# A change to a kernel

A Trainium2 kernel in raw Bass. Each change is traced through the code before it is run; then its result is given, and at the end why.

## The inputs

From the reference program:

~~~python
kernel_name = 'mk_adaln_d1_jaxref_r8_700f6c'
~~~

The reference program's inputs, by name, type and shape:

~~~text
L0_attn_hidden_states: float32 [4, 1024, 128]
L0_attn_Wqkv: float32 [384, 128]
L0_attn_bqkv: float32 [384]
L0_attn_Wd: float32 [128, 128]
L0_attn_bd: float32 [128]
L0_ffn_Wq: float32 [512, 128]
L0_ffn_keys: float32 [4, 128, 2, 64]
L0_ffn_down_embed: float32 [2048, 128]
L0_ffn_up_embed: float32 [2048, 128]
L0_ffn_Wg: float32 [512, 128]
L0_ffn_Wu: float32 [512, 128]
L0_ffn_Wd: float32 [128, 512]
L0_c: float32 [4, 128]
L0_wmod: float32 [128, 768]
~~~

## The kernel

This version passes the check below. Parts that the changes do not touch are left out, as marked.

~~~python
import concourse.bass as bass
from concourse import mybir
from contextlib import ExitStack
F32 = mybir.dt.float32
BF16 = mybir.dt.bfloat16
U32 = mybir.dt.uint32
ALU = mybir.AluOpType
ACT = mybir.ActivationFunctionType
AX = mybir.AxisListType
B, S, D = 4, 1024, 128
P = 128
NI = S // P
H, HD = 16, 8
G2 = H // 2
SCALE = HD ** -0.5
EPS = 1e-5
INTER, RH, NKEY, NEXP, TOPK = 512, 4, 128, 2048, 8
HALF = 64
NB = 32
NC = P // NB
KR = 48
SLOTS = RH * TOPK + 1
BIG = -1.0e30
C_ID, C_MASK, C_BONES = 0, P, 2 * P
C_COS = C_BONES + H
C_SIN = C_COS + S
C_EYE = C_SIN + S
C_DZ = C_EYE + NB * NB
C_IOTA = C_DZ + HD + 1
C_ALL = C_IOTA + TOPK
# ... lines 31 to 36 left out
    hh, d, g2 = row // 64, row // 8 % 8, row % 8
# ... lines 38 to 46 left out
def adaln_block(nc, x, wqkv, bqkv, wd, bd, wq, keys, down, up, wg, wu, wd2, cc, wmod, cst_in, out, STOP=3, dbg=None):
    ctx = ExitStack()
    with ctx:
        def sb(name, shape, dt=F32, at=ctx):
            return at.enter_context(nc.sbuf_tensor(name, shape, dt))
        def sem(name):
            return ctx.enter_context(nc.semaphore(name))
        def dram(name, shape, dt):
            return nc.dram_tensor(name, shape, dt, kind="Internal").ap()
        qs_d = dram("qs_d", [B, 2, KR, G2, S], BF16)
        ks_d = dram("ks_d", [B, 2, KR, G2, S], BF16)
        ed_d = dram("ed_d", [B, P, 2, G2, P], F32)
        rd_d = dram("rd_d", [B * H, P], F32)
        z_d = dram("z_d", [P, 2, NB, NB], F32)
        table = dram("table", [NEXP, 2 * D], F32)
        cst = sb("cst", [P, C_ALL])
        xs = sb("xs", [P, B, NI, D])
        mod = sb("mod", [P, B, 6, D])
# ... lines 65 to 68 left out
        ident = cst[:, C_ID:C_ID + P]
        pb = [ctx.enter_context(nc.psum_tensor(f"pb{i}", [P, 1024], F32)) for i in range(4)]
        names = ("w_in", "tab_in", "c_ready", "wt_ps", "wt_sb", "silu_c", "scb", "mod_ps", "mod_sb", "setup_dve", "pool_c",
                 "bias_ps",
                 "h_ready", "hT_ps", "hT_sb", "var_ready", "sd_ready", "proj", "rope", "parts", "parts_st", "prod_ready",
                 "ld_ps", "ld_sb", "v_ps", "v_sb",
                 "m_ld", "e_ld", "e_done", "rT_sb", "rn_ps", "max_lg", "max_red", "mx_ready", "mT_done", "qm_ready", "e_lg", "exp_done",
                 "av_done", "ed_masked", "ast_ready", "ast2_ready", "r_done", "r_evac", "ed_st", "a_ready",
                 "rd_ready", "rdT_ps", "rdT_sb", "rd_st", "x_ld", "es_ready", "z_ready", "z_st",
                 "vt_ld", "rr_ready", "px_done", "acur", "acc_done",
                 "ac_ready", "at_ps", "at_sb", "y_ps", "h2_ready", "var2", "sd2", "h2T_ps", "h2T_sb", "gu_ps", "sg", "act",
                 "mlp_ps", "q_ps", "q_sb", "sim_ps", "sim_red", "sub_ready", "ex_ready", "idx_ready", "gathered",
                 "dots", "silu_w", "g_free", "out_ready", "out_st", "act_own", "dve", "pool_own", "passed_dve", "passed_pe", "passed_pool")
        s = {n: sem(n) for n in names}
        def link(eng, ins, own, count):
            count[0] += 1
            ins.then_inc(own, 1)
            eng.wait_ge(own, count[0])
        def wait_alone(eng, what, value, passed):
            eng.wait_ge(s[what], value)
            eng.sem_inc(s[passed], 1)
        att = ExitStack()
        v_all = sb("v_all", [P, B, NI, H, HD], at=att)
        ldg = sb("ldg", [P, B, NI, H], at=att)
        km = sb("km", [P, G2, S], BF16, at=att)
        ke = sb("ke", [P, G2, S], BF16, at=att)
        qa = sb("qa", [P, G2, P], BF16, at=att)
        mx = sb("mx", [P, G2, P], BF16, at=att)
        identb = sb("identb", [P, P], BF16, at=att)
        maskb = sb("maskb", [P, P], BF16, at=att)
        prep = ExitStack()
        wnat = sb("wnat", [P, 24, D], at=prep)
        wrow = sb("wrow", [1, 3 * D], at=prep)
# ... lines 102 to 107 left out
        wm = sb("wm", [P, 6 * D], at=prep)
# ... lines 109 to 122 left out
        qm = sb("qm", [P, G2, P], BF16, at=att)
        mraw = sb("mraw", [P, H, 2], at=att)
        mfin = sb("mfin", [P, H], at=att)
        esub = sb("esub", [P, B, H], at=att)
        es = sb("es", [P, B, H], at=att)
        et = sb("et", [P, 2, 8, P], at=att)
        ed = sb("ed", [P, 2, G2, P], at=att)
        ast = sb("ast", [P, NI - 1, H, HD + 1], at=att)
        rsb = sb("rsb", [P, B, H, HD + 1], at=att)
        rdn = sb("rdn", [P, B, H], at=att)
        rn = sb("rn", [P, B, H, HD], at=att)
        rdT = sb("rdT", [B * H, P], at=att)
        xb = sb("xb", [P, 2, NB, NB], at=att)
        rdb = sb("rdb", [P, 2, NB], at=att)
        zb = sb("zb", [P, 2, NB, NB], at=att)
        tb = sb("tb", [P, 2, NB, NB], at=att)
        edb = sb("edb", [P, 2, 2, G2, P], at=att)
        vtb = sb("vtb", [P, 2, H, NB], at=att)
        rts = sb("rts", [P, 4, P], at=att)
        rr = sb("rr", [P, 2, H, HD], at=att)
        acur = sb("acur", [P, 2, H, HD], at=att)
        att.close()
        ffn = ctx
# ... lines 146 to 182 left out
        def chunks_before(i):
            return 4 * sum(2 * (j + 1) for j in range(i))
        def chunk(i, b, n):
            return chunks_before(i) + b * (2 * (i + 1)) + n
        def mcount(i):
            return H * (1 if i < 4 else 2)
        def mlg(i, b, n):
            return 4 * sum(mcount(j) for j in range(i)) + b * mcount(i) + n
        def off(i, b, n):
            return 4 * sum(2 * j for j in range(i)) + b * (2 * i) + n
        def blocks(i, n):
            res = []
            for k in range(4):
                for hh in range(2):
                    g2, j = (4 * n + k, i) if n < 2 else (4 * (n % 2) + k, (n - 2) // 2)
                    res.append((hh * 4 + k, g2, hh, j))
            return res
# ... lines 200 to 202 left out
        pacc = [t.rearrange("p (h d) -> p h d", h=H) for t in (pb[1][:, 512:640], pb[2][:, 0:128])]
        block = ctx.enter_context(nc.Block())
        NSETUP_IN = [0]
        @block.sync
        def _(sp):
            w = s["w_in"]
            def ld(dst, src):
                sp.dma_start(dst, src).then_inc(w, 16)
                NSETUP_IN[0] += 1
            ld(cst[:, :], cst_in)
# ... lines 213 to 230 left out
            with sp.Fori(0, B) as b:
                for qk, dst, order in ((0, qs_d, (0, 0, 1, 1, 0, 2)), (1, ks_d, (0, 1, 0, 1, 2, 0))):
                    sp.wait_ge(s["parts"], 2 * b + qk + 1)
                    for hh in range(2):
                        for r, part in enumerate(order):
                            sp.dma_start(dst[b, hh, r * HD:(r + 1) * HD, :, :].rearrange("d g s -> (d g) s"),
                                         qkp[64 * hh:64 * hh + 64, qk, part, :]).then_inc(s["parts_st"], 16)
            sp.wait_ge(s["parts_st"], 16 * 24 * B)
            if STOP < 2:
                return
            sp.wait_ge(s["pool_c"], 1)
            sp.sem_inc(s["ed_st"], 16)
            def load_max(i, b):
                for hh in range(2):
                    sp.dma_start(km[64 * hh:64 * hh + KR, :, 0:(i + 1) * P], ks_d[b, hh, :, :, 0:(i + 1) * P]).then_inc(s["m_ld"], 16)
                    sp.dma_start(qa[64 * hh:64 * hh + KR, :, :], qs_d[b, hh, :, :, i * P:(i + 1) * P]).then_inc(s["m_ld"], 16)
            def load_exp(i, b):
                for hh in range(2):
                    sp.dma_start(ke[64 * hh:64 * hh + KR, :, 0:(i + 1) * P], ks_d[b, hh, :, :, 0:(i + 1) * P]).then_inc(s["e_ld"], 16)
            def attend_dma(i, b, after):
                step = 4 * i + b
                sp.wait_ge(s["qm_ready"], step + 1)
                if after:
                    load_max(*after)
                sp.wait_ge(s["ed_masked"], step + 1)
                sp.dma_start(ed_d[b], ed[:, :, :, :]).then_inc(s["ed_st"], 16)
                sp.wait_ge(s["e_done"], step + 1)
                if after:
                    load_exp(*after)
            load_max(0, 0)
            load_exp(0, 0)
            for i in range(NI):
                with sp.Fori(0, B - 1) as b:
                    attend_dma(i, b, (i, b + 1))
                attend_dma(i, B - 1, (i + 1, 0) if i < NI - 1 else None)
                sp.wait_ge(s["ed_st"], 64 * (i + 1) + 16)
                sp.wait_ge(s["z_st"], 16 * i) if i else None
                for b in range(B):
                    for c in range(NC):
                        for hh in range(2):
                            sp.dma_start(xb[b * 32 + c * 8:b * 32 + c * 8 + 8, hh, :, :],
                                         ed_d[b, c * NB:(c + 1) * NB, hh, :, c * NB:(c + 1) * NB].rearrange("j g i -> g j i")
                                         ).then_inc(s["x_ld"], 16)
                sp.wait_ge(s["rdT_sb"], i + 1)
                sp.dma_start(rd_d, rdT[:, :]).then_inc(s["rd_st"], 16)
                sp.wait_ge(s["rd_st"], 16 * (i + 1))
                rv = rd_d.rearrange("(b g e) n -> b e g n", b=B, e=2)
                for b in range(B):
                    for c in range(NC):
                        for hh in range(2):
                            sp.dma_start(rdb[b * 32 + c * 8:b * 32 + c * 8 + 8, hh, :], rv[b, hh, :, c * NB:(c + 1) * NB]).then_inc(s["x_ld"], 16)
                sp.wait_ge(s["z_ready"], i + 1)
                sp.dma_start(z_d, zb[:, :, :, :]).then_inc(s["z_st"], 16)
                sp.wait_ge(s["z_st"], 16 * (i + 1))
                zv = z_d.rearrange("(b c g) e k i -> b c e k g i", b=B, c=NC)
                with sp.Fori(0, B // 2) as pair:
                    sp.wait_ge(s["a_ready"], 4 * i + 2 * pair + 1)
                    for m in range(2):
                        b = 2 * pair + m
                        sp.dma_start(edb[:, m, :, :, :], ed_d[b]).then_inc(s["vt_ld"], 16)
                        vv = vtb[:, m, :, :].rearrange("p (g e) i -> p e g i", e=2)
                        for c in range(NC):
                            for hh in range(2):
                                sp.dma_start(vv[c * NB:(c + 1) * NB, hh, :, :], zv[b, c, hh, :, :, :]).then_inc(s["vt_ld"], 16)
            if STOP < 3:
                return
            sp.wait_ge(s["tab_in"], 32)
            sp.wait_ge(s["pool_c"], 2)
            sp.dma_start(gbuf[:, SLOTS - 1, :], table[NEXP - 1:NEXP, :].broadcast_to([P, 2 * D])).then_inc(s["tab_in"], 16)
            with sp.Fori(0, NI) as i:
# ... lines 301 to 303 left out
            sp.wait_ge(s["out_st"], 16 * B * NI)
        @block.gpsimd
        def _(g):
            nc.gpsimd.memset(ones1[:, :], 1.0).then_inc(s["c_ready"], 1)
            nc.gpsimd.memset(km[:, :, :], 1.0).then_inc(s["c_ready"], 1)
            nc.gpsimd.memset(ke[:, :, :], 1.0).then_inc(s["c_ready"], 1)
            nc.gpsimd.memset(qa[:, :, :], 0.0).then_inc(s["c_ready"], 1)
            nc.gpsimd.memset(mx[:, :, :], 0.0).then_inc(s["c_ready"], 1)
            nc.gpsimd.memset(a_all[:, :, :, :, :], 1.0).then_inc(s["c_ready"], 1)
            g.wait_ge(s["c_ready"], 6)
            g.sem_inc(s["pool_c"], 1)
            zero = g.to_reg(0.0)
            last_gathered = g.to_reg(NEXP - 2)
            if STOP < 2:
                return
            for i in range(NI):
                half = (i + 1) // 2
                with g.Fori(0, B) as b:
                    step = 4 * i + b
                    if i:
                        g.wait_ge(s["a_ready"], 4 * i + 1)
                        g.wait_ge(s["av_done"], off(i, b, 0) - 2 * (i - half) + 2)
                        nc.gpsimd.tensor_copy(ast[:, 0:half, :, :], a_all[:, b, 0:half, :, :]).then_inc(s["ast_ready"], 1)
                        if i > half:
                            wait_alone(g, "r_done", step, "passed_pool")
                            nc.gpsimd.tensor_copy(ast[:, half:i, :, :], a_all[:, b, half:i, :, :]).then_inc(s["ast2_ready"], 1)
                    wait_alone(g, "exp_done", chunk(i, b, 1) + 1 + 2, "passed_pool")
                    nc.gpsimd.affine_select(out=ed[:, :, :, :], in_=ed[:, :, :, :], compare_op=ALU.is_ge, fill=zero, base=0,
                                            pattern=[[0, 2], [0, G2], [1, P]], channel_multiplier=-1).then_inc(s["ed_masked"], 1)
            if STOP < 3:
                return
            g.wait_ge(s["a_ready"], 4 * NI + 1)
            nc.gpsimd.memset(gbuf[:, :, :], 0.0).then_inc(s["pool_own"], 1)
            g.wait_ge(s["pool_own"], 1)
            g.sem_inc(s["pool_c"], 1)
            g.wait_ge(s["tab_in"], 48)
            with g.Fori(0, NI) as i:
                g.wait_ge(s["at_ps"], i + 1)
                nc.gpsimd.tensor_copy(ac[:, :, :, :], a_all[:, :, i, :, 0:HD]).then_inc(s["ac_ready"], 1)
                wait_alone(g, "idx_ready", i + 1, "passed_pool")
                for t in range(B):
# ... lines 345 to 350 left out
        def _(a):
# ... lines 352 to 367 left out
            a.sem_inc(s["exp_done"], 2)
            def exps(i, b):
                step = 4 * i + b
                for n in range(2 * (i + 1)):
                    a.wait_ge(s["e_lg"], chunk(i, b, n) + 1)
                    src = pb[1 + n % 2][:, :].rearrange("p (e k i) -> p e k i", e=2, k=4)
                    if n < 2:
                        if n == 0:
                            a.wait_ge(s["ed_st"], 16 * (step + 1))
                        dst = ed[:, :, 4 * n:4 * n + 4, :]
                    else:
                        a.wait_ge(s["av_done"], off(i, b, n - 2) + 1)
                        dst = et[:, n % 2, :, :].rearrange("p (e k) i -> p e k i", e=2)
                    nc.scalar.activation(dst, src, ACT.Exp, scale=SCALE).then_inc(s["exp_done"], 1)
                a.wait_ge(s["r_done"], step + 1)
                nc.scalar.activation(rts[:, :, :].rearrange("p g n -> p (g n)"), pb[3][:, 0:512], ACT.Copy).then_inc(s["rT_sb"], 1)
            for i in range(NI):
                with a.Fori(0, B - 1) as b:
                    exps(i, b)
                a.wait_ge(s["mx_ready"], 4 * (i + 1))
                nc.scalar.activation(es[:, :, :], esub[:, :, :], ACT.Exp, scale=SCALE).then_inc(s["es_ready"], 1)
                exps(i, B - 1)
                with a.Fori(0, B // 2) as pair:
                    for c in range(NC):
                        rows = slice(c * NB, (c + 1) * NB)
                        for m in range(2):
                            n = 8 * (2 * i + pair) + 2 * c + m
                            a.wait_ge(s["px_done"], n + 1)
                            if c == 0:
                                a.wait_ge(s["a_ready"], 4 * i + 2 * pair + 1)
                            nc.scalar.activation(acur[rows, m, :, :], px[m][rows, :, :], ACT.Copy).then_inc(s["acur"], 1)
            if STOP < 3:
                return
# ... lines 401 to 421 left out
        def _(pe):
# ... lines 423 to 431 left out
            pe.wait_ge(s["wt_sb"], 6)
            for b in range(B):
                if b:
                    pe.wait_ge(s["mod_sb"], b)
                mm(pb[0][:, 0:512], scb[:, b, :], wm[:, 0:512], start=True, stop=True)
                mm(pb[0][:, 512:768], scb[:, b, :], wm[:, 512:768], start=True, stop=True).then_inc(s["mod_ps"], 1)
            pe.wait_ge(s["c_ready"], 6)
            pe.wait_ge(s["setup_dve"], 1)
            for n in range(4):
                last = mm(pb[3][:, n:n + 1], brow[0:1, n, :], ones1[0:1, 0:1], start=True, stop=True)
            last.then_inc(s["bias_ps"], 1)
            with pe.Fori(0, B) as b:
                pe.wait_ge(s["h_ready"], b + 1)
# ... lines 445 to 468 left out
            def max_units(i, b):
                n = 0
                for h in range(H):
                    g2, hh = h // 2, h % 2
                    for c0 in range(0, (i + 1) * P, 512):
                        c1 = min(c0 + 512, (i + 1) * P)
                        if n == 0:
                            pe.wait_ge(s["m_ld"], 64 * (4 * i + b + 1))
                        bank = pb[0][:, (n % 2) * 512:(n % 2) * 512 + 512]
                        if n >= 2:
                            pe.wait_ge(s["max_red"], mlg(i, b, n - 1))
                        last = mm(bank[:, 0:c1 - c0], qa[64 * hh:64 * hh + KR, g2, :], km[64 * hh:64 * hh + KR, g2, c0:c1],
                                  start=True, stop=c1 < (i + 1) * P)
                        if c1 == (i + 1) * P:
                            last = mm(bank[:, i * P - c0:i * P - c0 + P], identb[:, :], maskb[:, :], start=False, stop=True)
                        last.then_inc(s["max_lg"], 1)
                        n += 1
                        yield
            def turn_maxima(i, b):
                pe.wait_ge(s["mx_ready"], 4 * i + b + 1)
                for g2 in range(G2):
                    last = mm(pb[0][:, g2 * P:(g2 + 1) * P], mx[:, g2, :], identb[:, :], start=True, stop=True)
                last.then_inc(s["mT_done"], 1)
            def attend(i, b, after):
                step = 4 * i + b
# ... lines 494 to 498 left out
                def multiply(n):
                    if n >= 2:
                        pe.wait_ge(s["exp_done"], chunk(i, b, n) + 3)
                        if n == 2:
                            pe.wait_ge(s["ast_ready"], 4 * (i - 1) + b + 1)
                        if n == 2 + 2 * half:
                            pe.wait_ge(s["ast2_ready"], 4 * (i - 2) + b + 1)
                    elif n == 0:
                        pe.wait_ge(s["ed_masked"], step + 1)
                    for k, g2, hh, j in blocks(i, n):
                        h = 2 * g2 + hh
                        q = h % 4
                        rhs = et[:, n % 2, k, :] if n >= 2 else ed[:, hh, g2, :]
                        lhs = ast[:, j, h, :] if n >= 2 else cst[:, C_DZ:C_DZ + HD + 1]
                        last = mm(rT[32 * q:32 * q + HD + 1, h // 4, :], lhs, rhs, start=q not in started, stop=True, skip_group_check=True)
                        started.add(q)
                    return last
                pe.wait_ge(s["e_ld"], 32 * (step + 1))
                pe.wait_ge(s["qm_ready"], step + 1)
                for n in range(total):
                    pe.wait_ge(s["exp_done"], chunk(i, b, n) + 1)
                    for k, g2, hh, j in blocks(i, n):
                        last = mm(pb[1 + n % 2][:, k * P:(k + 1) * P], ke[64 * hh:64 * hh + KR + 2, g2, j * P:(j + 1) * P],
                                  qm[64 * hh:64 * hh + KR + 2, g2, :], start=True, stop=True)
                    last.then_inc(s["e_lg"], 1)
                    if n == total - 1:
                        pe.wait_ge(s["e_lg"], chunk(i, b, n) + 1)
                        pe.sem_inc(s["e_done"], 1)
                    for _ in range(share):
                        next(units, None)
                    if n >= 3:
                        multiply(n - 1).then_inc(s["av_done"], 1)
                for _ in units:
                    pass
                if total > 2:
                    multiply(total - 1).then_inc(s["av_done"], 1)
                multiply(0)
                last = multiply(1)
                last.then_inc(s["r_done"], 1)
                if after:
                    turn_maxima(*after)
                pe.wait_ge(s["rT_sb"], step + 1)
                if i:
                    pe.wait_ge(s["r_evac"], step)
                for g4 in range(4):
                    last = mm(pb[3][:, 512 + g4 * P:512 + (g4 + 1) * P], rts[:, g4, :], ident, start=True, stop=True)
                last.then_inc(s["rn_ps"], 1)
            for _ in max_units(0, 0):
                pass
            turn_maxima(0, 0)
            for i in range(NI):
                with pe.Fori(0, B - 1) as b:
                    attend(i, b, (i, b + 1))
                attend(i, B - 1, (i + 1, 0) if i < NI - 1 else None)
                pe.wait_ge(s["rd_ready"], i + 1)
                mm(pb[1][0:B * H, 0:P], rdn[:, :, :].rearrange("p b h -> p (b h)"), ident, start=True, stop=True).then_inc(s["rdT_ps"], 1)
                with pe.Fori(0, B // 2) as pair:
                    two = 2 * i + pair
                    pe.wait_ge(s["vt_ld"], 2 * 16 * 9 * (two + 1))
                    for c in range(NC):
                        rows = slice(c * NB, (c + 1) * NB)
                        for m in range(2):
                            wait_alone(pe, "rr_ready", 8 * two + 2 * c + m + 1, "passed_pe")
                            for h in range(H):
                                last = mm(px[m][rows, h, :], vtb[rows, m, h, :], rr[rows, m, h, :], start=True, stop=True, skip_group_check=True)
                            last.then_inc(s["px_done"], 1)
                        if c < NC - 1:
                            for m in range(2):
                                wait_alone(pe, "acur", 8 * two + 2 * c + m + 1, "passed_pe")
                                for h in range(H):
                                    for to in range(c + 1, NC):
                                        last = mm(pacc[m][to * NB:(to + 1) * NB, h, :], edb[rows, m, h % 2, h // 2, to * NB:(to + 1) * NB],
                                                  acur[rows, m, h, :], start=(c == 0 and h == 0), stop=True, skip_group_check=True)
                                last.then_inc(s["acc_done"], 1)
                pe.wait_ge(s["acur"], 16 * (i + 1))
            if STOP < 3:
                return
            pe.sem_inc(s["at_ps"], 1)
            with pe.Fori(0, NI) as i:
# ... lines 578 to 592 left out
                for c in range(4):
                    if c >= 2:
                        pe.wait_ge(s["act"], 4 * i + c - 1)
                    mm(pb[1 + c % 2][:, 0:512], wT[:, 8 + c, :], hx, start=True, stop=True)
                    mm(pb[1 + c % 2][:, 512:1024], wT[:, 12 + c, :], hx, start=True, stop=True).then_inc(s["gu_ps"], 1)
                for c in range(4):
                    if c >= 2:
                        pe.wait_ge(s["q_sb"], 4 * i + c - 1)
                    mm(pb[0][:, (c % 2) * 512:(c % 2) * 512 + 512], wT[:, 4 + c, :], hx, start=True, stop=True).then_inc(s["q_ps"], 1)
                pe.wait_ge(s["act"], 4 * i + 4)
                for t in range(B):
# ... lines 604 to 618 left out
        def _(v):
            V = nc.vector
            n = [0]
            def lk(ins):
                link(v, ins, s["dve"], n)
            def restart():
                v.sem_clear(s["dve"])
                n[0] = 0
            v.wait_ge(s["w_in"], 16 * NSETUP_IN[0])
            v.wait_ge(s["c_ready"], 6)
            V.tensor_copy(identb[:, :], ident)
            lk(V.tensor_copy(maskb[:, :], cst[:, C_MASK:C_MASK + P]))
            v.wait_ge(s["wt_sb"], 1)
            for qk in range(2):
                src = wT[:, qk, :].rearrange("p (g e d) -> p e d g", g=G2, e=2)
                bsrc = wrow[0:1, qk * D:(qk + 1) * D].rearrange("p (g e d) -> p e d g", g=G2, e=2)
# ... lines 635 to 662 left out
            with v.Fori(0, B) as b:
# ... lines 664 to 671 left out
                v.wait_ge(s["dve"], n[0])
                V.tensor_scalar(rs[:, :], mv[:, :, 1], EPS, None, ALU.add).then_inc(s["var_ready"], 1)
                v.wait_ge(s["sd_ready"], b + 1)
                lk(V.reciprocal(rs[:, :], sd[:, :]))
# ... lines 676 to 699 left out
            v.sem_inc(s["a_ready"], 1)
# ... lines 701 to 704 left out
            def maxima(i, b):
                k = 0
                nch = 1 if i < 4 else 2
                for h in range(H):
                    for c in range(nch):
                        w = min(512, (i + 1) * P - 512 * c)
                        v.wait_ge(s["max_lg"], mlg(i, b, k) + 1)
                        V.reduce_max(mraw[:, h, c:c + 1], pb[0][:, (k % 2) * 512:(k % 2) * 512 + w], AX.X).then_inc(s["max_red"], 1)
                        k += 1
                v.wait_ge(s["max_red"], mlg(i, b, k))
                if nch == 2:
                    lk(V.tensor_tensor(mfin[:, :], mraw[:, :, 0], mraw[:, :, 1], ALU.max))
# ... lines 717 to 723 left out
                if i:
                    v.wait_ge(s["es_ready"], i)
                lk(V.tensor_tensor(eb, lb, mrow[:, :, :, KR], ALU.add))
                V.tensor_tensor(eb, eb, mrow[:, :, :, KR + 1], ALU.add).then_inc(s["mx_ready"], 1)
            def shifted_queries(i, b):
                v.wait_ge(s["mT_done"], 4 * i + b + 1)
                V.tensor_tensor(qm[:, :, :].rearrange("p g n -> p (g n)"), qa[:, :, :].rearrange("p g n -> p (g n)"), pb[0][:, :], ALU.add).then_inc(s["qm_ready"], 1)
            def attend_dve(i, b, after):
                restart()
                if after:
                    maxima(*after)
                    shifted_queries(*after)
                v.wait_ge(s["rn_ps"], 4 * i + b + 1)
                V.tensor_copy(rsb[:, b, :, :].rearrange("p (g q) d -> p g q d", g=4), rback[:, :, :, 0:HD + 1]).then_inc(s["r_evac"], 1)
            maxima(0, 0)
            shifted_queries(0, 0)
            for i in range(NI):
# ... lines 741 to 744 left out
                v.wait_ge(s["r_evac"], 4 * (i + 1))
                V.reciprocal(rdn[:, :, :], rsb[:, :, :, HD]).then_inc(s["rd_ready"], 1)
                v.wait_ge(s["es_ready"], i + 1)
                v.wait_ge(s["rd_ready"], i + 1)
                v.wait_ge(s["rdT_ps"], i + 1)
                V.tensor_copy(rdT[:, :], pb[1][0:B * H, 0:P]).then_inc(s["rdT_sb"], 1)
                lk(V.tensor_tensor(rn[:, :, :, :], v_all[:, :, i, :, :], es[:, :, :].unsqueeze(3).broadcast_to([P, B, H, HD]), ALU.mult))
                lk(V.tensor_tensor(rn[:, :, :, :], rn[:, :, :, :], rsb[:, :, :, 0:HD], ALU.add))
                lk(V.tensor_tensor(rn[:, :, :, :], rn[:, :, :, :], rdn[:, :, :].unsqueeze(3).broadcast_to([P, B, H, HD]), ALU.mult))
                if i:
                    v.wait_ge(s["z_st"], 16 * i)
                for e in range(2):
                    lk(V.tensor_copy(zb[:, e, :, :].rearrange("p k i -> p (k i)"), cst[:, C_EYE:C_EYE + NB * NB]))
                v.wait_ge(s["x_ld"], 16 * 64 * (i + 1))
                lk(V.tensor_tensor(xb[:, :, :, :], xb[:, :, :, :], rdb[:, :, :].unsqueeze(2).broadcast_to([P, 2, NB, NB]), ALU.mult))
                for j in range(NB - 1):
                    w, u = NB - 1 - j, j + 1
                    lk(V.tensor_tensor(tb[:, :, 0:u, 0:w], xb[:, :, j:j + 1, u:].broadcast_to([P, 2, u, w]),
                                       zb[:, :, 0:u, j:j + 1].broadcast_to([P, 2, u, w]), ALU.mult))
                    ins = V.tensor_tensor(zb[:, :, 0:u, u:], zb[:, :, 0:u, u:], tb[:, :, 0:u, 0:w], ALU.add)
                    if j < NB - 2:
                        lk(ins)
                    else:
                        ins.then_inc(s["z_ready"], 1)
                with v.Fori(0, B // 2) as pair:
                    two = 2 * i + pair
                    restart()
                    for c in range(NC):
                        rows = slice(c * NB, (c + 1) * NB)
                        for m in range(2):
                            b = 2 * pair + m
                            if c == 0:
                                V.tensor_copy(rr[rows, m, :, :], rn[rows, b, :, :]).then_inc(s["rr_ready"], 1)
                            else:
                                v.wait_ge(s["acc_done"], 6 * two + 2 * (c - 1) + m + 1)
                                lk(V.tensor_tensor(rr[rows, m, :, :], pacc[m][rows, :, :], rdn[rows, b, :].unsqueeze(2).broadcast_to([NB, H, HD]), ALU.mult))
                                V.tensor_tensor(rr[rows, m, :, :], rr[rows, m, :, :], rn[rows, b, :, :], ALU.add).then_inc(s["rr_ready"], 1)
                    for m in range(2):
                        v.wait_ge(s["acur"], 8 * two + 7 + m)
                        V.tensor_copy(a_all[:, 2 * pair + m, i, :, 0:HD], acur[:, m, :, :]).then_inc(s["a_ready"], 1)
            if STOP < 3:
                return
            v.sem_inc(s["g_free"], 1)
            with v.Fori(0, NI) as i:
# ... lines 789 to 799 left out
                v.wait_ge(s["dve"], n[0])
                V.tensor_scalar(rs2[:, :], mv2[:, :, 1], EPS, None, ALU.add).then_inc(s["var2"], 1)
                v.wait_ge(s["sd2"], i + 1)
                lk(V.reciprocal(rs2[:, :], sd2[:, :]))
# ... lines 804 to 826 left out
                TH = B * RH
# ... lines 828 to 876 left out
def kernel(**inputs):
# ... lines 878 to 885 left out
    args = [nc.dram_tensor(n, a.shape, mybir.dt.from_np(a.dtype), kind="ExternalInput").ap() for n, a in arrays.items()]
    args.append(nc.dram_tensor("out", (B, S, D), F32, kind="ExternalOutput").ap())
# ... lines 888 to 891 left out
~~~

## The check

Each version is built for the chip and then run in the instruction-level simulator with its race detector on. The run must end, and the outputs must be finite and agree with the reference within bounds. A version can fail by a data race, a semaphore race, a deadlock, NaN or inf, wrong values, a read of memory that it has not written, or a refusal by the build. The simulator fills memory that was never written with NaN and refuses most reads of bytes that still belong to an earlier tile.

## Change 1, to the kernel above

~~~diff
--- before.py
+++ after.py
@@ -55,7 +55,7 @@
             return nc.dram_tensor(name, shape, dt, kind="Internal").ap()
         qs_d = dram("qs_d", [B, 2, KR, G2, S], BF16)
         ks_d = dram("ks_d", [B, 2, KR, G2, S], BF16)
-        ed_d = dram("ed_d", [B, P, 2, G2, P], F32)
+        ed_d = dram("ed_d", [B, P, G2, 2, P], F32)
         rd_d = dram("rd_d", [B * H, P], F32)
         z_d = dram("z_d", [P, 2, NB, NB], F32)
         table = dram("table", [NEXP, 2 * D], F32)
@@ -72,9 +72,9 @@
                  "bias_ps",
                  "h_ready", "hT_ps", "hT_sb", "var_ready", "sd_ready", "proj", "rope", "parts", "parts_st", "prod_ready",
                  "ld_ps", "ld_sb", "v_ps", "v_sb",
-                 "m_ld", "e_ld", "e_done", "rT_sb", "rn_ps", "max_lg", "max_red", "mx_ready", "mT_done", "qm_ready", "e_lg", "exp_done",
+                 "m_ld", "kd_ld", "ke_ld", "ke2_ld", "q_ld", "rT_sb", "rn_ps", "max_lg", "max_red", "mx_ready", "mT_done", "qm_ready", "e_lg", "exp_done",
                  "av_done", "ed_masked", "ast_ready", "ast2_ready", "r_done", "r_evac", "ed_st", "a_ready",
-                 "rd_ready", "rdT_ps", "rdT_sb", "rd_st", "x_ld", "es_ready", "z_ready", "z_st",
+                 "rd_ready", "rdT_ps", "rdT_sb", "rd_st", "x_ld", "r_ld", "es_ready", "z_ready", "z_st",
                  "vt_ld", "rr_ready", "px_done", "acur", "acc_done",
                  "ac_ready", "at_ps", "at_sb", "y_ps", "h2_ready", "var2", "sd2", "h2T_ps", "h2T_sb", "gu_ps", "sg", "act",
                  "mlp_ps", "q_ps", "q_sb", "sim_ps", "sim_red", "sub_ready", "ex_ready", "idx_ready", "gathered",
@@ -126,7 +126,8 @@
         esub = sb("esub", [P, B, H], at=att)
         es = sb("es", [P, B, H], at=att)
         et = sb("et", [P, 2, 8, P], at=att)
-        ed = sb("ed", [P, 2, G2, P], at=att)
+        ed = sb("ed", [P, G2, 2, P], at=att)
+        kd = sb("kd", [P, G2, P], BF16, at=att)
         ast = sb("ast", [P, NI - 1, H, HD + 1], at=att)
         rsb = sb("rsb", [P, B, H, HD + 1], at=att)
         rdn = sb("rdn", [P, B, H], at=att)
@@ -136,7 +137,7 @@
         rdb = sb("rdb", [P, 2, NB], at=att)
         zb = sb("zb", [P, 2, NB, NB], at=att)
         tb = sb("tb", [P, 2, NB, NB], at=att)
-        edb = sb("edb", [P, 2, 2, G2, P], at=att)
+        edb = sb("edb", [P, 2, H, P], at=att)
         vtb = sb("vtb", [P, 2, H, NB], at=att)
         rts = sb("rts", [P, 4, P], at=att)
         rr = sb("rr", [P, 2, H, HD], at=att)
@@ -240,58 +241,71 @@
                 return
             sp.wait_ge(s["pool_c"], 1)
             sp.sem_inc(s["ed_st"], 16)
-            def load_max(i, b):
+            steps = [(i, b) for i in range(NI) for b in range(B)]
+            def load_km(i, b):
                 for hh in range(2):
                     sp.dma_start(km[64 * hh:64 * hh + KR, :, 0:(i + 1) * P], ks_d[b, hh, :, :, 0:(i + 1) * P]).then_inc(s["m_ld"], 16)
-                    sp.dma_start(qa[64 * hh:64 * hh + KR, :, :], qs_d[b, hh, :, :, i * P:(i + 1) * P]).then_inc(s["m_ld"], 16)
-            def load_exp(i, b):
+            def load_qa(i, b):
                 for hh in range(2):
-                    sp.dma_start(ke[64 * hh:64 * hh + KR, :, 0:(i + 1) * P], ks_d[b, hh, :, :, 0:(i + 1) * P]).then_inc(s["e_ld"], 16)
-            def attend_dma(i, b, after):
-                step = 4 * i + b
-                sp.wait_ge(s["qm_ready"], step + 1)
+                    sp.dma_start(qa[64 * hh:64 * hh + KR, :, :], qs_d[b, hh, :, :, i * P:(i + 1) * P]).then_inc(s["q_ld"], 16)
+            def load_kd(i, b):
+                for hh in range(2):
+                    sp.dma_start(kd[64 * hh:64 * hh + KR, :, :], ks_d[b, hh, :, :, i * P:(i + 1) * P]).then_inc(s["kd_ld"], 16)
+            def load_ke(i, b, part):
+                half = (i + 1) // 2
+                j0, j1 = ((0, half), (half, i))[part]
+                for hh in range(2):
+                    sp.dma_start(ke[64 * hh:64 * hh + KR, :, j0 * P:j1 * P], ks_d[b, hh, :, :, j0 * P:j1 * P]
+                                 ).then_inc(s[("ke_ld", "ke2_ld")[part]], 16)
+            load_km(0, 0)
+            load_qa(0, 0)
+            load_kd(0, 0)
+            sp.wait_ge(s["mx_ready"], 1)
+            load_km(0, 1)
+            for n, (i, b) in enumerate(steps):
+                after = steps[n + 1] if n + 1 < len(steps) else None
+                half = (i + 1) // 2
                 if after:
-                    load_max(*after)
-                sp.wait_ge(s["ed_masked"], step + 1)
+                    ia, ha = after[0], (after[0] + 1) // 2
+                    sp.wait_ge(s["qm_ready"], n + 1)
+                    load_qa(*after)
+                    sp.wait_ge(s["e_lg"], chunk(i, b, 1) + 1)
+                    load_kd(*after)
+                sp.wait_ge(s["ed_masked"], n + 1)
                 sp.dma_start(ed_d[b], ed[:, :, :, :]).then_inc(s["ed_st"], 16)
-                sp.wait_ge(s["e_done"], step + 1)
+                sp.wait_ge(s["ed_st"], 16 * (n + 2))
+                for c in range(NC):
+                    sp.dma_start(xb[b * 32 + c * 8:b * 32 + c * 8 + 8, :, :, :],
+                                 ed_d[b, c * NB:(c + 1) * NB, :, :, c * NB:(c + 1) * NB].rearrange("j g e i -> g e j i")
+                                 ).then_inc(s["x_ld"], 16)
                 if after:
-                    load_exp(*after)
-            load_max(0, 0)
-            load_exp(0, 0)
-            for i in range(NI):
-                with sp.Fori(0, B - 1) as b:
-                    attend_dma(i, b, (i, b + 1))
-                attend_dma(i, B - 1, (i + 1, 0) if i < NI - 1 else None)
-                sp.wait_ge(s["ed_st"], 64 * (i + 1) + 16)
-                sp.wait_ge(s["z_st"], 16 * i) if i else None
-                for b in range(B):
-                    for c in range(NC):
-                        for hh in range(2):
-                            sp.dma_start(xb[b * 32 + c * 8:b * 32 + c * 8 + 8, hh, :, :],
-                                         ed_d[b, c * NB:(c + 1) * NB, hh, :, c * NB:(c + 1) * NB].rearrange("j g i -> g j i")
-                                         ).then_inc(s["x_ld"], 16)
-                sp.wait_ge(s["rdT_sb"], i + 1)
-                sp.dma_start(rd_d, rdT[:, :]).then_inc(s["rd_st"], 16)
-                sp.wait_ge(s["rd_st"], 16 * (i + 1))
-                rv = rd_d.rearrange("(b g e) n -> b e g n", b=B, e=2)
-                for b in range(B):
-                    for c in range(NC):
-                        for hh in range(2):
-                            sp.dma_start(rdb[b * 32 + c * 8:b * 32 + c * 8 + 8, hh, :], rv[b, hh, :, c * NB:(c + 1) * NB]).then_inc(s["x_ld"], 16)
-                sp.wait_ge(s["z_ready"], i + 1)
-                sp.dma_start(z_d, zb[:, :, :, :]).then_inc(s["z_st"], 16)
-                sp.wait_ge(s["z_st"], 16 * (i + 1))
-                zv = z_d.rearrange("(b c g) e k i -> b c e k g i", b=B, c=NC)
-                with sp.Fori(0, B // 2) as pair:
-                    sp.wait_ge(s["a_ready"], 4 * i + 2 * pair + 1)
-                    for m in range(2):
-                        b = 2 * pair + m
-                        sp.dma_start(edb[:, m, :, :, :], ed_d[b]).then_inc(s["vt_ld"], 16)
-                        vv = vtb[:, m, :, :].rearrange("p (g e) i -> p e g i", e=2)
+                    if ia:
+                        sp.wait_ge(s["e_lg"], chunk(i, b, 2 + 2 * min(ha, i) - 1) + 1)
+                        load_ke(*after, 0)
+                    if n + 2 < len(steps):
+                        sp.wait_ge(s["mx_ready"], n + 2)
+                        load_km(*steps[n + 2])
+                    if ia > ha:
+                        sp.wait_ge(s["e_lg"], chunk(i, b, 2 * (i + 1) - 1) + 1)
+                        load_ke(*after, 1)
+                if b == B - 1:
+                    sp.wait_ge(s["rdT_sb"], i + 1)
+                    sp.dma_start(rd_d, rdT[:, :]).then_inc(s["rd_st"], 16)
+                    sp.wait_ge(s["rd_st"], 16 * (i + 1))
+                    rv = rd_d.rearrange("(b g e) (c n) -> b c g e n", b=B, e=2, c=NC)
+                    for bb in range(B):
                         for c in range(NC):
-                            for hh in range(2):
-                                sp.dma_start(vv[c * NB:(c + 1) * NB, hh, :, :], zv[b, c, hh, :, :, :]).then_inc(s["vt_ld"], 16)
+                            sp.dma_start(rdb[bb * 32 + c * 8:bb * 32 + c * 8 + 8, :, :], rv[bb, c]).then_inc(s["r_ld"], 16)
+                    sp.wait_ge(s["z_ready"], i + 1)
+                    sp.dma_start(z_d, zb[:, :, :, :]).then_inc(s["z_st"], 16)
+                    sp.wait_ge(s["z_st"], 16 * (i + 1))
+                    zv = z_d.rearrange("(b c g) e k i -> b c k (g e) i", b=B, c=NC)
+                    for pair in range(B // 2):
+                        sp.wait_ge(s["a_ready"], 4 * i + 2 * pair + 1)
+                        for m in range(2):
+                            sp.dma_start(edb[:, m, :, :], ed_d[2 * pair + m].rearrange("j g e i -> j (g e) i")).then_inc(s["vt_ld"], 16)
+                            for c in range(NC):
+                                sp.dma_start(vtb[c * NB:(c + 1) * NB, m, :, :], zv[2 * pair + m, c]).then_inc(s["vt_ld"], 16)
             if STOP < 3:
                 return
             sp.wait_ge(s["tab_in"], 32)
@@ -307,10 +321,11 @@
             nc.gpsimd.memset(ones1[:, :], 1.0).then_inc(s["c_ready"], 1)
             nc.gpsimd.memset(km[:, :, :], 1.0).then_inc(s["c_ready"], 1)
             nc.gpsimd.memset(ke[:, :, :], 1.0).then_inc(s["c_ready"], 1)
+            nc.gpsimd.memset(kd[:, :, :], 1.0).then_inc(s["c_ready"], 1)
             nc.gpsimd.memset(qa[:, :, :], 0.0).then_inc(s["c_ready"], 1)
             nc.gpsimd.memset(mx[:, :, :], 0.0).then_inc(s["c_ready"], 1)
             nc.gpsimd.memset(a_all[:, :, :, :, :], 1.0).then_inc(s["c_ready"], 1)
-            g.wait_ge(s["c_ready"], 6)
+            g.wait_ge(s["c_ready"], 7)
             g.sem_inc(s["pool_c"], 1)
             zero = g.to_reg(0.0)
             last_gathered = g.to_reg(NEXP - 2)
@@ -374,7 +389,7 @@
                     if n < 2:
                         if n == 0:
                             a.wait_ge(s["ed_st"], 16 * (step + 1))
-                        dst = ed[:, :, 4 * n:4 * n + 4, :]
+                        dst = ed[:, 4 * n:4 * n + 4, :, :].rearrange("p k e i -> p e k i")
                     else:
                         a.wait_ge(s["av_done"], off(i, b, n - 2) + 1)
                         dst = et[:, n % 2, :, :].rearrange("p (e k) i -> p e k i", e=2)
@@ -435,7 +450,7 @@
                     pe.wait_ge(s["mod_sb"], b)
                 mm(pb[0][:, 0:512], scb[:, b, :], wm[:, 0:512], start=True, stop=True)
                 mm(pb[0][:, 512:768], scb[:, b, :], wm[:, 512:768], start=True, stop=True).then_inc(s["mod_ps"], 1)
-            pe.wait_ge(s["c_ready"], 6)
+            pe.wait_ge(s["c_ready"], 7)
             pe.wait_ge(s["setup_dve"], 1)
             for n in range(4):
                 last = mm(pb[3][:, n:n + 1], brow[0:1, n, :], ones1[0:1, 0:1], start=True, stop=True)
@@ -473,7 +488,8 @@
                     for c0 in range(0, (i + 1) * P, 512):
                         c1 = min(c0 + 512, (i + 1) * P)
                         if n == 0:
-                            pe.wait_ge(s["m_ld"], 64 * (4 * i + b + 1))
+                            pe.wait_ge(s["m_ld"], 32 * (4 * i + b + 1))
+                            pe.wait_ge(s["q_ld"], 32 * (4 * i + b + 1))
                         bank = pb[0][:, (n % 2) * 512:(n % 2) * 512 + 512]
                         if n >= 2:
                             pe.wait_ge(s["max_red"], mlg(i, b, n - 1))
@@ -508,22 +524,23 @@
                     for k, g2, hh, j in blocks(i, n):
                         h = 2 * g2 + hh
                         q = h % 4
-                        rhs = et[:, n % 2, k, :] if n >= 2 else ed[:, hh, g2, :]
+                        rhs = et[:, n % 2, k, :] if n >= 2 else ed[:, g2, hh, :]
                         lhs = ast[:, j, h, :] if n >= 2 else cst[:, C_DZ:C_DZ + HD + 1]
                         last = mm(rT[32 * q:32 * q + HD + 1, h // 4, :], lhs, rhs, start=q not in started, stop=True, skip_group_check=True)
                         started.add(q)
                     return last
-                pe.wait_ge(s["e_ld"], 32 * (step + 1))
+                pe.wait_ge(s["kd_ld"], 32 * (step + 1))
                 pe.wait_ge(s["qm_ready"], step + 1)
                 for n in range(total):
                     pe.wait_ge(s["exp_done"], chunk(i, b, n) + 1)
+                    if n == 2:
+                        pe.wait_ge(s["ke_ld"], 32 * (4 * (i - 1) + b + 1))
+                    if n == 2 + 2 * half:
+                        pe.wait_ge(s["ke2_ld"], 32 * (4 * (i - 2) + b + 1))
                     for k, g2, hh, j in blocks(i, n):
-                        last = mm(pb[1 + n % 2][:, k * P:(k + 1) * P], ke[64 * hh:64 * hh + KR + 2, g2, j * P:(j + 1) * P],
-                                  qm[64 * hh:64 * hh + KR + 2, g2, :], start=True, stop=True)
+                        keys_of = kd[64 * hh:64 * hh + KR + 2, g2, :] if n < 2 else ke[64 * hh:64 * hh + KR + 2, g2, j * P:(j + 1) * P]
+                        last = mm(pb[1 + n % 2][:, k * P:(k + 1) * P], keys_of, qm[64 * hh:64 * hh + KR + 2, g2, :], start=True, stop=True)
                     last.then_inc(s["e_lg"], 1)
-                    if n == total - 1:
-                        pe.wait_ge(s["e_lg"], chunk(i, b, n) + 1)
-                        pe.sem_inc(s["e_done"], 1)
                     for _ in range(share):
                         next(units, None)
                     if n >= 3:
@@ -532,11 +549,10 @@
                     pass
                 if total > 2:
                     multiply(total - 1).then_inc(s["av_done"], 1)
-                multiply(0)
-                last = multiply(1)
-                last.then_inc(s["r_done"], 1)
                 if after:
                     turn_maxima(*after)
+                multiply(0)
+                multiply(1).then_inc(s["r_done"], 1)
                 pe.wait_ge(s["rT_sb"], step + 1)
                 if i:
                     pe.wait_ge(s["r_evac"], step)
@@ -554,7 +570,7 @@
                 mm(pb[1][0:B * H, 0:P], rdn[:, :, :].rearrange("p b h -> p (b h)"), ident, start=True, stop=True).then_inc(s["rdT_ps"], 1)
                 with pe.Fori(0, B // 2) as pair:
                     two = 2 * i + pair
-                    pe.wait_ge(s["vt_ld"], 2 * 16 * 9 * (two + 1))
+                    pe.wait_ge(s["vt_ld"], 2 * 16 * 5 * (two + 1))
                     for c in range(NC):
                         rows = slice(c * NB, (c + 1) * NB)
                         for m in range(2):
@@ -567,7 +583,7 @@
                                 wait_alone(pe, "acur", 8 * two + 2 * c + m + 1, "passed_pe")
                                 for h in range(H):
                                     for to in range(c + 1, NC):
-                                        last = mm(pacc[m][to * NB:(to + 1) * NB, h, :], edb[rows, m, h % 2, h // 2, to * NB:(to + 1) * NB],
+                                        last = mm(pacc[m][to * NB:(to + 1) * NB, h, :], edb[rows, m, h, to * NB:(to + 1) * NB],
                                                   acur[rows, m, h, :], start=(c == 0 and h == 0), stop=True, skip_group_check=True)
                                 last.then_inc(s["acc_done"], 1)
                 pe.wait_ge(s["acur"], 16 * (i + 1))
@@ -625,7 +641,7 @@
                 v.sem_clear(s["dve"])
                 n[0] = 0
             v.wait_ge(s["w_in"], 16 * NSETUP_IN[0])
-            v.wait_ge(s["c_ready"], 6)
+            v.wait_ge(s["c_ready"], 7)
             V.tensor_copy(identb[:, :], ident)
             lk(V.tensor_copy(maskb[:, :], cst[:, C_MASK:C_MASK + P]))
             v.wait_ge(s["wt_sb"], 1)
@@ -755,7 +771,8 @@
                     v.wait_ge(s["z_st"], 16 * i)
                 for e in range(2):
                     lk(V.tensor_copy(zb[:, e, :, :].rearrange("p k i -> p (k i)"), cst[:, C_EYE:C_EYE + NB * NB]))
-                v.wait_ge(s["x_ld"], 16 * 64 * (i + 1))
+                v.wait_ge(s["x_ld"], 16 * 16 * (i + 1))
+                v.wait_ge(s["r_ld"], 16 * 16 * (i + 1))
                 lk(V.tensor_tensor(xb[:, :, :, :], xb[:, :, :, :], rdb[:, :, :].unsqueeze(2).broadcast_to([P, 2, NB, NB]), ALU.mult))
                 for j in range(NB - 1):
                     w, u = NB - 1 - j, j + 1
~~~

### Trace

1. Hunks, in order.
- `ed_d` and `ed`: the `2` and `G2` axes swap.
- Semaphores: `e_ld` and `e_done` go; `kd_ld`, `ke_ld`, `ke2_ld`, `q_ld`, `r_ld` come.
- SBUF: new `kd = sb("kd", [P, G2, P], BF16, at=att)` between `ed` and `ast`; `edb` becomes `[P, 2, H, P]`.
- SP: the attention loop is unrolled over 32 steps; `km`, `qa`, `kd` and two parts of `ke` load separately; `xb` loads inside each step; `rdb`, `vtb` use fewer DMAs.
- Pool: a memset of `kd`; the printed `c_ready` waits go 6 to 7.
- ACT: `dst` is a view of the new `ed`.
- PE: waits on `m_ld`/`q_ld`, `kd_ld`, `ke_ld`, `ke2_ld`; diagonal keys from `kd`; `turn_maxima` before `multiply(0)`; `vt_ld` 160 per pair.
- DVE: `x_ld` and `r_ld`, 256 each per block.

2. Layout. In `ed`, head h = 2*g2 + hh. ACT writes `ed[:, 4n:4n+4, :, :]` viewed as `p e k i`, matching source `(e k i)`. PE reads `ed[:, g2, hh, :]`. `(g e)` in `edb` has g stride 256 and e stride 128, so it merges to h; PE reads `edb[rows, m, h, ...]`. In `z_d` g steps 2048 and e 1024, so `(g e)` merges too, and `vtb[rows, m, h, :]` is the same head. `xb` gets [8, 2, 32, 32] on both sides and `rdb` [8, 2, 32]. Each SBUF destination takes partitions from its leading dim. The layout agrees.

3. Counts. `x_ld`: 4 batches * 4 c * 16 = 256 per block, equal to `16 * 16 * (i + 1)`. `r_ld`: likewise 256. `vt_ld`: 2 * (1 + 4) * 16 = 160 per pair, equal to `2 * 16 * 5`. `m_ld`, `q_ld`, `kd_ld`: 32 per step. `ke_ld` starts with block 1, so step (1,0) waits 32 * 1; `ke2_ld` starts at block 2 (`ia > ha`: 2 > 1), and its PE wait is `4 * (i - 2) + b + 1`. At i = 7, half = 4, part 0 is j 0..3 and part 1 is j 4..6, first used at n = 10 = 2 + 2*half. No gap.

4. Are the reloads safe? `load_qa(after)` follows `qm_ready` n+1, after DVE has read `qa`. `load_km(steps[n + 2])` follows `mx_ready` n+2, after all maxima of step n+1. `load_kd(after)` follows `e_lg` of chunk 1, the last user of `kd`. `load_ke` part 0 from (1,3) to (2,0): ha = 1, the wait is chunk n = 3, the last use of j = 0. Part 1 waits for the last chunk. `e_lg` rides on the matmul itself, and the Trainium skill's PSUM page says engine-attached updates fire on completion. These close.

5. Can `xb` or `ed_d` be overwritten early? In block i+1 the first `xb` load comes after SP has passed `sp.wait_ge(s["z_ready"], i + 1)`, so the multiply reading `xb` is done. The store into `ed_d[0]` in block i+1 needs `ed_masked`, which needs new exps, which need PE logits issued after PE's `vt_ld` waits of block i; the `edb` reads have landed. `xb` reads wait on `ed_st` 16*(n+2): initial 16 plus n+1 stores. Closed.

6. Does the new order hang? Step 0: `load_km(0,0)` and `load_qa(0,0)` feed the first maxima, `mx_ready` reaches 1, `km(0,1)` loads, `qm_ready` 1 releases `qa`. PE chunk 0 of step 0 needs `kd_ld` 32, issued at the start. Its units then need `m_ld` 64 and `q_ld` 64, both issued before SP waits on `ed_masked`. `turn_maxima(*after)` needs `mx_ready` n+2, produced from units already drained. For (i,3) that maxima needs `es_ready`, which ACT issues before `exps(i, B - 1)`. PE writes pb[0] there, while `multiply` writes `rT`, evacuated by ACT from pb[3]. No cycle.

7. Who writes `kd` before its first read, and who else owns the bytes? PE reads rows 64*hh to 64*hh + 50. DMA fills 48 of them (`KR`); rows 48, 49, 112, 113 rely on the new memset of 1.0. Pool issues it as the fourth instruction, with no wait ahead of it.
`km`, `ke`, `qa`, `mx` are memset there too, but they are allocated before `prep = ExitStack()`. `kd` is allocated after the `prep` buffers, alongside `qm`, `et` and `ed`. The `att` allocations are split around `prep`, and every memset attention buffer sits on the early side. The closing of `prep` is among left-out lines 109 to 122; the printed split, and the `att.close()` idiom before `ffn = ctx`, show the intent: later `att` buffers reuse setup bytes. `gbuf`, a later-phase buffer, is accordingly memset only after `g.wait_ge(s["a_ready"], 4 * NI + 1)`.

8. Which bytes? From the start of the reused area: `qm` 2048, `mraw` 128, `mfin` 64, `esub` 256, `es` 256, `et` 8192, `ed` 8192, total 19136. `kd` covers 19136 to 21184 per partition. On the setup side: `wnat` 24*128*4 = 12288, `wrow` 1536, together 13824; then lines 102 to 107 (left out); then `wm` 3072; then more. `prep` holds at least 16896 bytes in the printed names alone. The six unseen lines need only add about 2.2 KiB for `wm` to reach `kd`; buffers such as `scb` and `brow`, used in setup but not declared in print, fit there. Otherwise later projection temporaries lie under `kd`.

9. Does anything order the memset against setup? SP's loads begin at once: `sp.dma_start(dst, src).then_inc(w, 16)`, no `c_ready` wait. So if `kd` lies on `wm`, its setup load is unordered with Pool's memset. If it lies on a buffer that DVE writes after `c_ready` 7, there is no race, but the ones in rows 48, 49, 112, 113 are lost, and nothing rewrites them before PE multiplies them with the shift rows of `qm`: the exponent's shift is then wrong.

10. Weighing. The rearranged DMAs, counts and waits close. The early memset of `kd` on bytes belonging to setup does not: a data race with setup accesses is met first, at the head of the program. The exact neighbour rests on left-out lines. The forecast is a data race.

Verdict before the run: it fails with a data race (chance of passing: 9 in 100).

### Result

The version failed with a data race.

~~~text
RaceCondition: Single-core race (core 0)
WRITE(wm) without proper synchronization with prior op WRITE(kd) which is Pool instruction #8, but this WRITE is only synchronized with Pool instructions through #4. The current op is SDMA packets on HWDGE queue of SP (qSPDynamicHW) engines 0,1,2,3,4,5,6,7,8,9,10,11,12,13,14,15 (#14 on engine 0).
Prior Instruction I-1232 :  PL Memset out=[dt.bfloat16@kd_set:[[1024, 128], [1, 1024]]] mode=Const constant=16256  update:S[c_ready]++1
Current Instruction I-66 :  SP DMACopy out=[dt.float32@wm_set:[[768, 128], [1, 768]]] in=[dt.float32@L0_wmod_set:[[768, 128], [1, 768]]] queue=qSPDynamicHW mode=Copy oob_is_err=True cce_op=AluOpType.bypass single_packet=False ant_dge_precooked=True  update:S[w_in]+=16
~~~

## Trying a fix

Steps 7 to 9 found this fault. The new memset of `kd`, Pool instruction #8, meets SP's setup load WRITE(wm), which is ordered only after Pool instructions through #4. Allocating `kd` before `prep`, beside `ke`, removes the shared bytes; a delayed memset would rest on left-out waits.

~~~diff
--- before.py
+++ after.py
@@ -97,4 +97,5 @@
         identb = sb("identb", [P, P], BF16, at=att)
         maskb = sb("maskb", [P, P], BF16, at=att)
+        kd = sb("kd", [P, G2, P], BF16, at=att)
         prep = ExitStack()
         wnat = sb("wnat", [P, 24, D], at=prep)
@@ -128,5 +129,4 @@
         et = sb("et", [P, 2, 8, P], at=att)
         ed = sb("ed", [P, G2, 2, P], at=att)
-        kd = sb("kd", [P, G2, P], BF16, at=att)
         ast = sb("ast", [P, NI - 1, H, HD + 1], at=att)
         rsb = sb("rsb", [P, B, H, HD + 1], at=att)
~~~

With `kd` before `prep`, no setup buffer shares its bytes, so the early memset is safe and its ones survive until PE reads them. The later attention total is unchanged, while the setup total grows by 2048 bytes per partition, and the left-out buffers decide whether that fits. The reload waits and counts appear to close. A second hidden race or a left-out use of the changed counts remains the main risk. Chance of passing: 84 in 100.

The patched version passed the check.

The run confirms that allocating `kd` before `prep` removes the fault and that the 2048 bytes more during setup fit; the patched version was not run on a chip. The patch cures the fault and adds no order. Every reordered load of the change stays; the cost is that `kd` no longer reuses setup bytes. It stands after `maskb`, not directly "beside `ke`", which matters nothing, since both places precede `prep`.

## Why change 1 failed

The rule that decides the case comes from the message: a write must be synchronized with another engine's prior write to the same bytes. Before the change, the attention buffers memset at the head of the Pool program, `km`, `ke`, `qa` and `mx`, were all allocated ahead of `prep = ExitStack()`, so no setup buffer shared their bytes and their memsets needed no order against setup.

A chip would be exposed too: the Trainium skill's architecture page says engines synchronize only through semaphores and calls unsynced access to one memory a real hazard. Either `wm` takes ones into the modulation matmul, or the load destroys the ones in `kd` (not run).

The trace in hindsight. The forecast of a data race was right. Step 7 decided it, with the early memset and the late allocation; step 9 added that the setup loads do not wait for that memset.

Step 7's "fourth instruction" counts only the printed memsets; the message numbers this one #8. Step 8's sums hold: 19136 before `kd`, 21184 after; 12288 + 1536 + 3072 = 16896. They assume that reuse starts where `prep` started, and what the left-out lines hold was a guess; the step left the neighbour open. Step 9 expected the load of `wm` to be unordered, and the load was reported.

The result settles that `kd` overlaps `wm`. Step 9's other branch, lost ones under a buffer that DVE writes, is not what was reported. The patched version bears out the closings of steps 2 to 6 in the simulator.

To carry over. When a change adds a buffer that is memset at the head of an engine's program, check whether it can share bytes with temporary setup buffers. A buffer allocated before their scope opens, and not closed before it opens, does not share them. One allocated after that scope closes may, and then its memset must be ordered after the last setup access to those bytes.
